# A change to a kernel

A Trainium2 kernel in raw Bass. Each change is traced through the code before it is run; then its result is given, and at the end why.

## The inputs

From the reference program:

~~~python
kernel_name = 'mk_cond_resid_d4_seqx_r2_4bebe5'
~~~

The reference program's inputs, by name, type and shape:

~~~text
x: float32 [32, 128, 2048]
cond_128: float32 [32, 128]
fside_S_0: float32 [128]
L0_cond_W0: float32 [128, 128]
L0_cond_b0: float32 [128]
L0_cond_W1: float32 [128, 128]
L0_cond_b1: float32 [128]
L0_cond_W2: float32 [128, 8]
L0_cond_b2: float32 [8]
L0_cond_weight: float32 [8, 128, 128, 1]
L0_cond_bias_k: float32 [8, 128]
L1_cond_weight: float32 [128, 32, 9]
L1_cond_c_weight: float32 [128, 128]
L2_cond_W0: float32 [128, 128]
L2_cond_b0: float32 [128]
L2_cond_W1: float32 [128, 128]
L2_cond_b1: float32 [128]
L2_cond_W2: float32 [128, 8]
L2_cond_b2: float32 [8]
L2_cond_weight: float32 [8, 128, 128, 1]
L2_cond_bias_k: float32 [8, 128]
L3_cond_W0: float32 [128, 128]
L3_cond_b0: float32 [128]
L3_cond_W1: float32 [128, 128]
L3_cond_b1: float32 [128]
L3_cond_W2: float32 [128, 8]
L3_cond_b2: float32 [8]
L3_cond_weight: float32 [8, 128, 128, 1]
L3_cond_bias_k: float32 [8, 128]
~~~

## The kernel

This version passes the check below. Parts that the changes do not touch are left out, as marked.

~~~python
import itertools
from contextlib import ExitStack
import concourse.bass as bass
from concourse import mybir
F32 = mybir.dt.float32
F32R = mybir.dt.float32r
ALU = mybir.AluOpType
ACT = mybir.ActivationFunctionType
AX_X = mybir.AxisListType.X
P = 128
B = 32
L = 2048
K = 8
PH = 4
G = 4
CG = P // G
T = L // PH
TAPS = 9
SHIFTS = 3
TAPMATS = SHIFTS * PH
NL = 3
OG = 16
NOG = P // OG
HO = OG // G
LANES = 4
MIXES = NL * NOG
BY_SCALAR = [t % 2 == 0 or t in (9, 21) for t in range(MIXES)]
DIAGONAL = OG * (LANES - 1) + HO
DMA = 16
PAIR = 2
QUAD = 4
HALVES = 2
PER = PH // HALVES
YBUFS = 4
CONV_A = 18
LAG = 2
# ... lines 37 to 40 left out
N_ONES = N_B2 + K
NB = NL * B
NET_COLS = N_ONES + NB
def rows(g):
    return slice(CG * g, CG * (g + 1))
def wait(eng, semaphore, value):
    if value > 0:
        eng.wait_ge(semaphore, value)
def cond_resid_kernel(nc, x, net, consts, mix, bias, conv, c_weight, w3, out):
    with ExitStack() as ctx:
        def sb(name, shape, dt=F32):
            return ctx.enter_context(nc.sbuf_tensor(name, shape, dt))
        def sem(name):
            return ctx.enter_context(nc.semaphore(name))
        def two(name, shape, dt=F32):
            return [sb(f"{name}{j}", shape, dt) for j in range(2)]
# ... lines 57 to 59 left out
        x1_hi = two("x1_hi", [P, PH, T + 2], F32R)
        x1_lo = two("x1_lo", [P, PH, T + 2], F32R)
# ... lines 62 to 64 left out
        a0_hi = two("a0_hi", [P, G, P], F32R)
        a0_lo = two("a0_lo", [P, G, P], F32R)
# ... lines 67 to 70 left out
        a0_all = sb("a0_all", [P, B, P])
        m_all = sb("m_all", [P, B, P])
        conv_hi = sb("conv_hi", [P, TAPMATS, P], F32R)
        conv_lo = sb("conv_lo", [P, TAPMATS, P], F32R)
        c0_all = sb("c0_all", [P, B])
        d_all = sb("d_all", [P, G, B])
        e_all = sb("e_all", [P, B])
        consts_sb = sb("consts_sb", [P, P + DIAGONAL + HO + 1 + CG])
        eye_sb, diagonal_sb = consts_sb[:, 0:P], consts_sb[:, P:P + DIAGONAL]
        mask_sb = consts_sb[:, P + DIAGONAL:P + DIAGONAL + HO]
        fside_sb = consts_sb[:, P + DIAGONAL + HO:P + DIAGONAL + HO + 1]
        eye32_sb = consts_sb[:, P + DIAGONAL + HO + 1:]
        a0_dram = nc.dram_tensor("a0_pairs", [B // PAIR, P, PAIR * P], F32).ap()
        d_dram = nc.dram_tensor("d_rows", [P, B], F32).ap()
        m_dram = nc.dram_tensor("m_pairs", [B // PAIR, P, PAIR * P], F32).ap()
        conv_f = sb("conv_f", [P, TAPMATS, P])
        cw_sb = sb("cw_sb", [P, P])
        d_sb = sb("d_sb", [P, B])
        bias_sb = sb("bias_sb", [K, NL, P])
        att3_diag = sb("att3_diag", [K, K, B])
        ones_k = sb("ones_k", [K, P])
        idle_sb = sb("idle_sb", [P, 2 * P], F32R)
# ... lines 93 to 101 left out
        att_t = sb("att_t", [K, NL, B])
# ... lines 103 to 105 left out
        mix_f, mix_diagonal = [], []
# ... lines 107 to 115 left out
        def x_parts(n, h):
            if n == 1:
                return x2_hi[1][:, PER * h:PER * (h + 1)], x2_lo[1][:, PER * h:PER * (h + 1)]
            return x_hi[h][:], x_lo[h][:]
# ... lines 120 to 126 left out
        def banks(name, n):
            return ctx.enter_context(nc.psum_tensor(name, [P, n, T], F32))
        cv_ps = banks("cv_ps", G)
        aux_ps = banks("aux_ps", G)
# ... lines 131 to 140 left out
        e_loaded = sem("e_loaded")
        x_loaded = [sem(f"x_loaded{j}") for j in range(2)]
        x_first = [sem(f"x_first{j}") for j in range(2)]
        a0_rep_loaded = [sem(f"a0_rep_loaded{j}") for j in range(2)]
        m_rep_loaded = [sem(f"m_rep_loaded{j}") for j in range(2)]
        stored = [sem(f"stored{j}") for j in range(YBUFS)]
        a0_saved = [sem(f"a0_saved{j}") for j in range(2)]
        m_saved = [sem(f"m_saved{j}") for j in range(2)]
        chain = sem("chain")
# ... lines 150 to 168 left out
        bias_out = sem("bias_out")
        c2_att_ready = sem("c2_att_ready")
        e_made = sem("e_made")
        e_out = sem("e_out")
        m_made = sem("m_made")
        m_out = sem("m_out")
        zero_cols = sem("zero_cols")
        conv_split = sem("conv_split")
        a0_split = sem("a0_split")
        m_split = sem("m_split")
        x_hi_done = sem("x_hi_done")
        x_lo_done = sem("x_lo_done")
        l0_done = sem("l0_done")
        x1_hi_done = sem("x1_hi_done")
        x1_lo_done = sem("x1_lo_done")
        conv_done = sem("conv_done")
        x2_hi_done = sem("x2_hi_done")
        x2_lo_done = sem("x2_lo_done")
        y_done = sem("y_done")
        y_out = sem("y_out")
        last_out = sem("last_out")
        prep_ps = [cv_ps[:, 2, :], cv_ps[:, 3, :], cv_ps[:, 0, :], cv_ps[:, 1, :]]
        RING = len(prep_ps)
        mix_ps = [*prep_ps, aux_ps[:, 2, :], aux_ps[:, 3, :], aux_ps[:, 0, :]]
        MIX_RING = len(mix_ps)
        def mix_bank(t):
            return mix_ps[t % MIX_RING].rearrange("p (j b o) -> p b j o", j=G, b=B)
        def mix_columns(t):
            layer, u = t // NOG, t % NOG
            to = a0_all if layer == 0 else a23_all[layer - 1]
            return to[:, :, OG * u:OG * (u + 1)].rearrange("p b (j o) -> p b j o", j=G)
        def mix_taken(t):
            return mix_out_a if BY_SCALAR[t] else mix_out_v, sum(by == BY_SCALAR[t] for by in BY_SCALAR[:t + 1])
        h_ps = [[cv_ps[:, h, 0:B]] + [aux_ps[:, 2 * h + n, 0:B] for n in range(NL - 1)] for h in range(2)]
        logits_ps = cv_ps[:, 2, 0:K]
        att_ps = aux_ps[:, 0, 0:NB].rearrange("p (n b) -> p n b", b=B)
        att_t_ps = aux_ps[0:K, 1, 0:NB].rearrange("k (n b) -> k n b", b=B)
        c0_ps, d_ps, c2_ps, e_ps = (aux_ps[:, 1, P + B * i:P + B * (i + 1)] for i in range(4))
        att3_ps = aux_ps[:, 1, 2 * P:2 * P + K * B].rearrange("p (k n) -> p k n", k=K)
        block = ctx.enter_context(nc.Block())
        @block.sync
        def _(sp):
            def load_half(n, h):
                sp.dma_start(x_sb[n % 2][:, PER * h:PER * (h + 1)],
                             x[n, :, PER * h:PER * (h + 1), :]).then_inc(x_first[h], DMA)
            def load(n):
                wait(sp, x_lo_done, HALVES * (n - 1))
                sp.dma_start(x_sb[n % 2][:], x[n]).then_inc(x_loaded[n % 2], DMA)
            def save(src, scratch, first, last, saved):
                sp.dma_start(scratch[first:last].rearrange("q p x -> p q x"),
                             src[:, PAIR * first:PAIR * last, :].rearrange("p (q n) m -> p q (n m)",
                                                                           n=PAIR)).then_inc(saved, DMA)
            def replicate(scratch, dst, loaded, pair, phases):
                for p in phases:
                    sp.dma_start(dst[rows(p), pair % 2].rearrange("c g n m -> c g (n m)"),
                                 scratch[pair].rearrange("(g c) x -> c g x", g=G)).then_inc(loaded[pair % 2], DMA)
            def replicate_a0(pair, phases):
                if pair < B // PAIR:
                    sp.wait_ge(a0_saved[min(pair, 1)], DMA)
                    wait(sp, a0_split, 2 * PAIR * (pair - 1))
                    replicate(a0_dram, a0_rep, a0_rep_loaded, pair, phases)
            def replicate_m(pair, phases):
                if pair < B // PAIR:
                    sp.wait_ge(m_saved[min(PAIR * pair // QUAD, 1)], DMA)
                    wait(sp, m_split, 2 * PAIR * (pair - 1))
                    replicate(m_dram, m_rep, m_rep_loaded, pair, phases)
            def store_phase(n, p):
                k = HALVES * n + p // PER
                done = 2 * (n - (B - 2)) + p // 2 + 1
                if p % 2 == 0:
                    sp.wait_ge(y_out, PH * (B - 2) + done)
                else:
                    sp.wait_ge(last_out, done)
                sp.dma_start(out[n, :, p, :], y_all[:, k % YBUFS, p % PER]).then_inc(stored[k % YBUFS], DMA)
            def store(n, h):
                k = HALVES * n + h
                sp.wait_ge(y_out, PH * n + PER * (h + 1))
                sp.dma_start(out[n, :, PER * h:PER * (h + 1), :], y_all[:, k % YBUFS]).then_inc(stored[k % YBUFS], DMA)
            sp.dma_start(net_sb[:, :N_W1], net[:, :N_W1]).then_inc(net_loaded, DMA)
            sp.dma_start(net_sb[:, N_W1:], net[:, N_W1:]).then_inc(net2_loaded, DMA)
            sp.dma_start(mix_f[0], mix[:, 0]).then_inc(mix_loaded[0], DMA)
            sp.dma_start(consts_sb[:], consts).then_inc(consts_loaded, DMA)
            sp.dma_start(cw_sb[:], c_weight).then_inc(c_weight_loaded, DMA)
            for n in range(1, NL):
                sp.dma_start(mix_f[n], mix[:, n]).then_inc(mix_loaded[n], DMA)
            sp.dma_start(bias_sb[:], bias.rearrange("k (n m) -> k n m", n=NL)).then_inc(bias_loaded, DMA)
            load_half(0, 0)
            load_half(0, 1)
            sp.dma_start(w3_sb, w3.rearrange("p (k m) -> p k m", k=K)).then_inc(e_loaded, DMA)
            sp.dma_start(conv_f[:], conv).then_inc(conv_loaded, DMA)
            sp.wait_ge(d_ready, 1)
            sp.dma_start(d_dram, d_sb[:]).then_inc(d_saved, DMA)
            sp.wait_ge(*mix_taken(NOG - 2))
            sp.wait_ge(*mix_taken(NOG - 1))
            save(a0_all, a0_dram, 0, 1, a0_saved[0])
            replicate_a0(0, range(PH))
            load(1)
            save(a0_all, a0_dram, 1, B // PAIR, a0_saved[1])
            load(2)
            sp.wait_ge(d_saved, DMA)
            for p in range(PH):
                sp.dma_start(d_all[rows(p)], d_dram.rearrange("(g c) b -> c g b", g=G)).then_inc(d_loaded, DMA)
            sp.wait_ge(mix_made, MIXES)
            replicate_a0(1, range(PH))
            sp.wait_ge(m_out, 1)
            save(m_all, m_dram, 0, QUAD // PAIR, m_saved[0])
            sp.wait_ge(e_made, 1)
            sp.wait_ge(bias_out, 1)
            replicate_m(0, range(PH))
            load(3)
            sp.wait_ge(m_out, B // QUAD)
            save(m_all, m_dram, QUAD // PAIR, B // PAIR, m_saved[1])
            for n in range(B):
# ... lines 282 to 295 left out
        def _(pe):
            def hidden(layer, n):
                pe.wait_ge(net2_loaded if layer else net_loaded, DMA)
                if layer:
                    pe.wait_ge(gelus[0], n + 1)
                w, a = (w1_sb[:, n, :], hid0[:, n, :]) if layer else (w0_sb[:, n, :], cond_sb)
                pe.matmul(h_ps[layer][n], w, a, start=True, stop=True).then_inc(h_made[layer], 1)
            def logits():
                pe.matmul(logits_ps[0:NB], ones_sb, b2_sb, start=True, stop=False, skip_group_check=True)
                for n in range(NL):
                    pe.wait_ge(gelus[1], n + 1)
                    mm = pe.matmul(logits_ps[rows(n)], hid1[:, n, :], w2_sb[:, n, :], start=False, stop=True,
                                   skip_group_check=True)
                mm.then_inc(logits_made, 1)
            def attention():
                pe.wait_ge(consts_loaded, DMA)
                pe.wait_ge(shares_ready, 1)
                pe.matmul(att_ps.rearrange("p n b -> p (n b)"), shares[:].rearrange("q c k o -> q (c k o)"),
                          eye_sb[0:NB, 0:NB], start=True, stop=True).then_inc(att_made, 1)
                bias_d()
                pe.matmul(att_t_ps.rearrange("k n b -> k (n b)"), shares[:, 0, :, 0], eye_sb[0:NB, 0:NB], start=True,
                          stop=True).then_inc(att_t_made, 1)
            def fill(n):
                for _ in range(n):
                    pe.matmul(prep_ps[1][:, 0:2 * P], idle_sb[:, 0:P], idle_sb[:], start=True, stop=True)
            def bias_d():
                pe.wait_ge(c_weight_loaded, DMA)
                pe.matmul(d_ps, cw_sb[:], cond_sb, start=True, stop=True)
            def mixtures(c):
                for _ in range(c):
                    yield
                for t in range(c, MIXES, LANES):
                    layer, h = t // NOG, t % NOG // LANES
                    if t % NOG == 0:
                        pe.wait_ge(mix_eyed[layer], 2)
                        pe.wait_ge(spread_ready, layer + 1)
                    if MIX_RING <= t:
                        pe.wait_ge(*mix_taken(t - MIX_RING))
                    elif t == MIX_RING - 1:
                        pe.wait_ge(spread_ready, NL)
                    for j in range(G):
                        mm = pe.matmul(mix_ps[t % MIX_RING][:, P * j:P * (j + 1)], mix_f[layer][rows(c), G * h + j, :],
                                       spread[rows(c), layer].rearrange("p b o -> p (b o)"), start=True, stop=True)
                        if j == G - 1:
                            mm.then_inc(mix_made, 1)
                        yield
            def quad_product(m):
                if m == 0:
                    pe.wait_ge(*mix_taken(MIXES - 2))
                    pe.wait_ge(*mix_taken(MIXES - 1))
                wait(pe, m_out, m + 1 - RING)
                for k in range(QUAD):
                    n = QUAD * m + k
                    mm = pe.matmul(prep_ps[m % RING][:, P * k:P * (k + 1)], a23_all[0][:, n, :],
                                   a23_all[1][:, n, :], start=True, stop=True)
                mm.then_inc(m_made, 1)
            def biases():
                pe.wait_ge(bias_loaded, DMA)
                pe.wait_ge(ones_set, 1)
                pe.wait_ge(att3_diag_ready, 1)
                pe.wait_ge(d_ready, 1)
                pe.matmul(c0_ps, bias_sb[:, 0, :], att_t[:, 0, :], start=True, stop=True)
                pe.matmul(att3_ps.rearrange("p k n -> p (k n)"), ones_k[:], att3_diag[:].rearrange("j k n -> j (k n)"),
                          start=True, stop=True)
                pe.matmul(c2_ps, bias_sb[:, 1, :], att_t[:, 1, :], start=True, stop=True).then_inc(c_made, 1)
            def bias_e(options):
                if 0 in options:
                    pe.wait_ge(e_loaded, DMA)
                    pe.wait_ge(c2_att_ready, 1)
                    for n in range(1, NL):
                        pe.matmul(e_ps, bias_sb[:, n, :], att_t[:, n, :], start=(n == 1), stop=False)
                for k in options:
                    mm = pe.matmul(e_ps, w3_sb[:, k, :], c2_att[:, k, :], start=False, stop=(k == K - 1))
                return mm
            def layer0_steps(n, p):
                if n == 0 and p == 0:
                    pe.wait_ge(e_out, 1)
                pe.wait_ge(a0_split, 2 * (n + 1))
                wait(pe, y_out, PH * (n - 3) + p + 1)
                if n in (1, 2):
                    pe.wait_ge(x1_lo_done, PH * (n - 1) + p + 1)
                i, steps = 0, 3 * G
                for g in range(G):
                    h = g // PER
                    if g % PER == 0:
                        pe.wait_ge(x_lo_done, HALVES * n + h + 1)
                    hi, lo = x_parts(n, h)
                    for w, a in ((a0_hi, hi), (a0_lo, hi), (a0_hi, lo)):
                        mm = pe.matmul(aux_ps[:, p, :], w[n % 2][rows(p), g, :], a[rows(p), g % PER, :],
                                       start=(i == 0), stop=(i == steps - 1))
                        i += 1
                        if i == steps:
                            mm.then_inc(l0_done, 1)
                        yield
            def conv_steps(n, g):
                if n == 0 and g == 0:
                    pe.wait_ge(conv_split, 2)
                    pe.wait_ge(zero_cols, 4)
                    pe.wait_ge(m_out, B // QUAD)
                if g == 0:
                    pe.wait_ge(x1_lo_done, PH * (n + 1))
                wait(pe, x2_lo_done, PH * (n - 1) + g + 1)
                i, steps = 0, 3 * TAPMATS
                for j in range(TAPMATS):
# ... lines 400 to 407 left out
            def out_bank(n, p):
                return (cv_ps if n == B - 1 else aux_ps)[:, p, :]
# ... lines 410 to 432 left out
            def lane(g):
                for _ in range(LAG * g):
                    yield
                for n in range(B - 1):
                    yield from layer0_steps(n + 1, g)
                    conv = conv_steps(n, g)
                    if 0 < n < B - 2:
                        yield from itertools.islice(conv, CONV_A)
                        yield from out_steps(n - 1, g)
                    yield from conv
                yield from out_steps(B - 3, g)
                yield from conv_steps(B - 1, g)
                yield from out_steps(B - 2, g)
                yield from out_steps(B - 1, g)
            def in_turn(quads, steps=None):
                for _ in itertools.count() if steps is None else range(steps):
                    if not sum([next(q, True) is None for q in quads]):
                        break
# ... lines 451 to 453 left out
                hidden(0, n)
            for n in range(NL):
                hidden(1, n)
            logits()
            fill(8)
            attention()
            mixing = [mixtures(c) for c in range(LANES)]
            in_turn(mixing, 3 * G)
            biases()
            in_turn(mixing, 2 * G)
            bias_e(range(0, 4))
            in_turn(mixing)
            bias_e(range(4, K)).then_inc(e_made, 1)
            for m in range(4):
                quad_product(m)
            in_turn([layer0_steps(0, p) for p in range(PH)])
            for m in range(4, B // QUAD):
                quad_product(m)
            in_turn([lane(g) for g in range(G)])
        @block.scalar
        def _(act):
            def gelu(layer, n):
                bias, to = ((b0_sb, hid0), (b1_sb, hid1))[layer]
                act.wait_ge(h_made[layer], n + 1)
                nc.scalar.activation(to[:, n, :], h_ps[layer][n], ACT.Gelu, bias=bias[:, n:n + 1]).then_inc(gelus[layer], 1)
            def mix_evacuate(t):
                act.wait_ge(mix_made, t + 1)
                nc.scalar.activation(mix_columns(t), mix_bank(t), ACT.Identity).then_inc(mix_out_a, 1)
            for layer in range(2):
                for n in range(NL):
                    gelu(layer, n)
            act.wait_ge(logits_less_max, 1)
            nc.scalar.activation(lexp[:], lsub[:], ACT.Exp, accum_out=lsum[:]).then_inc(exp_done, 1)
            def split_second_x_hi(h):
                act.wait_ge(x_loaded[1], DMA)
                act.wait_ge(x_hi_done, HALVES + h)
                nc.scalar.activation(x_parts(1, h)[0], x_sb[1][:, PER * h:PER * (h + 1)],
                                     ACT.Identity).then_inc(x_hi_done, 1)
            def x1_out(n, phases=range(PH)):
                for p in phases:
                    act.wait_ge(l0_done, PH * n + p + 1)
                    nc.scalar.activation(x1_hi[n % 2][:, p, 1:T + 1], aux_ps[:, p, :], ACT.Identity,
                                         bias=c0_all[:, n:n + 1]).then_inc(x1_hi_done, 1)
            def x2_out(n):
                if n == 0:
                    act.wait_ge(d_loaded, PH * DMA)
                for g in range(G):
                    act.wait_ge(conv_done, PH * n + g + 1)
                    nc.scalar.activation(x2_hi[n % 2][:, g, :], cv_ps[:, g, :], ACT.Identity,
                                         bias=d_all[:, g, n:n + 1]).then_inc(x2_hi_done, 1)
            def evacuate_y(n, phases=range(PH)):
                for p in phases:
                    k = HALVES * n + p // PER
                    if p % PER == 0:
                        wait(act, stored[k % YBUFS], DMA * (k // YBUFS))
                    act.wait_ge(y_done, PH * n + p + 1)
                    bank = cv_ps if n == B - 1 else aux_ps
                    nc.scalar.activation(y_all[:, k % YBUFS, p % PER, :], bank[:, p, :], ACT.Identity,
                                         bias=e_all[:, n:n + 1]).then_inc(y_out, 1)
            def m_evacuate(m):
                act.wait_ge(m_made, m + 1)
                nc.scalar.activation(m_all[:, QUAD * m:QUAD * (m + 1), :].rearrange("p n m -> p (n m)"),
                                     prep_ps[m % RING], ACT.Identity).then_inc(m_out, 1)
            for t in range(MIXES):
                if BY_SCALAR[t]:
                    mix_evacuate(t)
            for m in range(3):
                m_evacuate(m)
            split_second_x_hi(0)
            m_evacuate(3)
            split_second_x_hi(1)
            act.wait_ge(bias_out, 1)
            x1_out(0)
            for m in range(4, B // QUAD):
                m_evacuate(m)
            for n in range(B):
                if 0 < n:
                    x2_out(n - 1)
                if n + 1 < B:
                    x1_out(n + 1)
                if n == 1:
                    act.wait_ge(e_out, 1)
                if 0 < n < B - 2:
                    evacuate_y(n - 1)
# ... lines 538 to 542 left out
        def _(pool):
# ... lines 544 to 547 left out
            def add_identity(n):
                pool.wait_ge(mix_loaded[n], DMA)
                for diagonal in mix_diagonal[n]:
                    nc.gpsimd.tensor_tensor(diagonal, diagonal, diagonal_sb.unsqueeze(1).to_broadcast([P, G, DIAGONAL]),
                                            ALU.add).then_inc(mix_eyed[n], 1)
            def split_first_x(h):
                pool.wait_ge(x_first[h], DMA)
                src, (hi, lo) = x_sb[0][:, PER * h:PER * (h + 1)], x_parts(0, h)
                nc.gpsimd.tensor_copy(hi, src).then_inc(x_hi_done, 1)
                pool.wait_ge(x_hi_done, h + 1)
                nc.gpsimd.tensor_tensor(lo, src, hi.bitcast(F32), ALU.subtract).then_inc(x_lo_done, 1)
            def split_a0(n):
                pair = n // PAIR
                src = a0_rep[:, pair % 2, :, n % PAIR, :]
                pool.wait_ge(a0_rep_loaded[pair % 2], DMA * PH * (pair // 2 + 1))
                wait(pool, l0_done, PH * (n - 1))
                nc.gpsimd.tensor_copy(a0_hi[n % 2][:], src).then_inc(a0_split, 1)
                pool.wait_ge(a0_split, 2 * n + 1)
                nc.gpsimd.tensor_tensor(a0_lo[n % 2][:], src, a0_hi[n % 2][:].bitcast(F32),
                                        ALU.subtract).then_inc(a0_split, 1)
            def split_m(n):
                pair = n // PAIR
                src = m_rep[:, pair % 2, :, n % PAIR, :]
                pool.wait_ge(m_rep_loaded[pair % 2], DMA * PH * (pair // 2 + 1))
                wait(pool, y_done, PH * (n - 1))
                nc.gpsimd.tensor_copy(m_hi[n % 2][:], src).then_inc(m_split, 1)
                pool.wait_ge(m_split, 2 * n + 1)
                nc.gpsimd.tensor_tensor(m_lo[n % 2][:], src, m_hi[n % 2][:].bitcast(F32),
                                        ALU.subtract).then_inc(m_split, 1)
            pool.wait_ge(consts_loaded, DMA)
            pool.wait_ge(shares_ready, 1)
            for n in range(1, NL):
                add_identity(n)
            for h in range(HALVES):
                split_first_x(h)
            pool.wait_ge(conv_loaded, DMA)
            for q in range(PH):
                centre = conv_f[:, PH + q, rows(q)]
                nc.gpsimd.tensor_tensor(centre, centre, eye32_sb, ALU.add).then_inc(pool_chain, 1)
            pool.wait_ge(pool_chain, PH)
            nc.gpsimd.tensor_copy(conv_hi[:], conv_f[:]).then_inc(conv_split, 1)
            pool.wait_ge(conv_split, 1)
            nc.gpsimd.tensor_tensor(conv_lo[:], conv_f[:], conv_hi[:].bitcast(F32), ALU.subtract).then_inc(conv_split, 1)
            split_a0(0)
            split_a0(1)
            for n in range(B):
                if n + 2 < B:
                    split_a0(n + 2)
                split_m(n)
        @block.vector
        def _(dve):
            steps = [0]
            def after(ins):
                steps[0] += 1
                ins.then_inc(chain, 1)
                dve.wait_ge(chain, steps[0])
            def mix_evacuate(t):
                dve.wait_ge(mix_made, t + 1)
                nc.vector.tensor_copy(mix_columns(t), mix_bank(t)).then_inc(mix_out_v, 1)
            def split_x_lo(n, h):
                dve.wait_ge(x_hi_done, HALVES * n + h + 1)
                wait(dve, x_lo_done, (HALVES + h) * (n == 1))
                hi, lo = x_parts(n, h)
                nc.vector.tensor_tensor(lo, x_sb[n % 2][:, PER * h:PER * (h + 1)], hi.bitcast(F32),
                                        ALU.subtract).then_inc(x_lo_done, 1)
            def split_x_hi(n, h):
                dve.wait_ge(x_loaded[n % 2], DMA * ((n + 1) // 2 if n % 2 else n // 2))
                wait(dve, l0_done, PH * (n if n > 2 else 1))
                dve.wait_ge(x_hi_done, HALVES * n + h)
                nc.vector.tensor_copy(x_hi[h][:], x_sb[n % 2][:, PER * h:PER * (h + 1)]).then_inc(x_hi_done, 1)
            def split_x(n, h):
                split_x_hi(n, h)
                split_x_lo(n, h)
            def x1_out(n):
                for p in range(PH):
                    dve.wait_ge(x1_hi_done, PH * n + p + 1)
                    nc.vector.scalar_tensor_tensor(x1_lo[n % 2][:, p, 1:T + 1], aux_ps[:, p, :], c0_all[:, n:n + 1],
                                                   x1_hi[n % 2][:, p, 1:T + 1].bitcast(F32), ALU.add,
                                                   ALU.subtract).then_inc(x1_lo_done, 1)
            def x2_out(n):
                if n == 0:
                    dve.wait_ge(d_loaded, PH * DMA)
                for g in range(G):
                    dve.wait_ge(x2_hi_done, PH * n + g + 1)
                    nc.vector.scalar_tensor_tensor(x2_lo[n % 2][:, g, :], cv_ps[:, g, :], d_all[:, g, n:n + 1],
                                                   x2_hi[n % 2][:, g, :].bitcast(F32), ALU.add,
                                                   ALU.subtract).then_inc(x2_lo_done, 1)
            def spread_shares(layer):
                nc.vector.tensor_tensor(spread[:, layer], att_ps[:, layer, :].unsqueeze(2).to_broadcast([P, B, HO]),
                                        mask_sb.unsqueeze(1).to_broadcast([P, B, HO]), ALU.mult).then_inc(spread_ready, 1)
# ... lines 638 to 649 left out
            nc.vector.tensor_scalar(shares[:], lexp[:].unsqueeze(1).unsqueeze(3).to_broadcast([NB, LANES, K, HO]), linv[:],
                                    None, ALU.mult).then_inc(shares_ready, 1)
            dve.wait_ge(att_made, 1)
            for layer in range(NL):
                spread_shares(layer)
            dve.wait_ge(att_t_made, 1)
            nc.vector.tensor_copy(att_t[:], att_t_ps).then_inc(att_t_ready, 1)
            nc.vector.tensor_tensor(att3_diag[:], att_t_ps[:, 2, :].unsqueeze(1).to_broadcast([K, K, B]),
                                    eye_sb[0:K, 0:K].unsqueeze(2).to_broadcast([K, K, B]),
                                    ALU.mult).then_inc(att3_diag_ready, 1)
            nc.vector.tensor_scalar(d_sb[:], d_ps, fside_sb, None, ALU.add).then_inc(d_ready, 1)
            for t in range(2 * LANES):
                if not BY_SCALAR[t]:
                    mix_evacuate(t)
            dve.wait_ge(c_made, 1)
            nc.vector.tensor_copy(c0_all[:], c0_ps).then_inc(bias_out, 1)
            after(nc.vector.tensor_copy(c2_sb[:], c2_ps))
            nc.vector.tensor_tensor(c2_att[:], att3_ps, c2_sb[:].unsqueeze(1).to_broadcast([P, K, B]),
                                    ALU.mult).then_inc(c2_att_ready, 1)
            for t in range(2 * LANES, MIXES):
                if not BY_SCALAR[t]:
                    mix_evacuate(t)
            dve.wait_ge(e_made, 1)
            nc.vector.tensor_copy(e_all[:], e_ps).then_inc(e_out, 1)
            split_x_lo(1, 0)
            split_x_lo(1, 1)
            dve.wait_ge(bias_out, 1)
            x1_out(0)
            split_x(2, 0)
            split_x(2, 1)
            for n in range(B + 1):
                if 0 < n:
                    x2_out(n - 1)
                if n + 1 < B:
# ... lines 684 to 695 left out
_INS = ["x", "net", "consts", "mix", "bias", "conv", "c_weight", "w3"]
def kernel(**inputs):
# ... lines 698 to 702 left out
    def stack(name, axis):
        return np.stack([a[f"{n}_cond_{name}"] for n in layers], axis=axis)
# ... lines 705 to 712 left out
    def by_columns(m):
        return m.reshape(K, 2, LANES, G, HO, P).transpose(2, 0, 4, 1, 3, 5).reshape(P, NOG, P)
    w = [a[f"{n}_cond_weight"][..., 0] for n in layers]
    laid = {
# ... lines 717 to 720 left out
                                                              axis=1),
                                               np.zeros((P - NL, K + NB), np.float32)])], axis=1),
        "consts": np.concatenate([np.eye(P, dtype=np.float32), np.eye(LANES * OG, DIAGONAL, dtype=np.float32).reshape(
                                      LANES, 1, OG, DIAGONAL)[:, :, :HO].repeat(K, 1).reshape(P, DIAGONAL),
                                  np.tile(np.eye(HO, dtype=np.float32), (LANES * K, 1)),
                                  a["fside_S_0"].reshape(P, 1),
                                  np.tile(np.eye(CG, dtype=np.float32), (G, 1))], axis=1),
        "mix": np.stack([by_columns(w[0]), by_columns(w[1].transpose(0, 2, 1)), by_columns(w[2])], axis=1),
        "bias": stack("bias_k", 1).reshape(K, NL * P),
        "w3": w[2].transpose(2, 0, 1).reshape(P, K * P),
        "conv": conv.reshape(P, TAPMATS, P),
        "c_weight": a["L1_cond_c_weight"].T,
    }
    nc = bacc.Bacc("TRN2", target_bir_lowering=False, num_devices=1)
    arrays, args = {}, []
    for name in _INS:
        v = np.ascontiguousarray(laid[name])
        arrays[f"in_{name}_dram"] = v
        args.append(nc.dram_tensor(f"in_{name}_dram", v.shape, mybir.dt.from_np(v.dtype), kind="ExternalInput").ap())
    args.append(nc.dram_tensor("out_dram", (B, P, PH, T), F32, kind="ExternalOutput").ap())
# ... lines 741 to 744 left out
~~~

## The check

Each version is built for the chip and then run in the instruction-level simulator with its race detector on. The run must end, and the outputs must be finite and agree with the reference within bounds. A version can fail by a data race, a semaphore race, a deadlock, NaN or inf, wrong values, a read of memory that it has not written, or a refusal by the build. The simulator fills memory that was never written with NaN and refuses most reads of bytes that still belong to an earlier tile.

## Change 1, to the kernel above

~~~diff
--- before.py
+++ after.py
@@ -24,7 +24,8 @@
 HO = OG // G
 LANES = 4
 MIXES = NL * NOG
-BY_SCALAR = [t % 2 == 0 or t in (9, 21) for t in range(MIXES)]
+BY_SCALAR = [t in (0, 2, 4, 6, 8, 9, 10, 12, 14, 16, 18, 19, 21, 22) for t in range(MIXES)]
+EARLY = 4 * LANES
 DIAGONAL = OG * (LANES - 1) + HO
 DMA = 16
 PAIR = 2
@@ -75,11 +76,12 @@
         c0_all = sb("c0_all", [P, B])
         d_all = sb("d_all", [P, G, B])
         e_all = sb("e_all", [P, B])
-        consts_sb = sb("consts_sb", [P, P + DIAGONAL + HO + 1 + CG])
+        consts_sb = sb("consts_sb", [P, P + DIAGONAL + HO + 1 + P])
         eye_sb, diagonal_sb = consts_sb[:, 0:P], consts_sb[:, P:P + DIAGONAL]
         mask_sb = consts_sb[:, P + DIAGONAL:P + DIAGONAL + HO]
         fside_sb = consts_sb[:, P + DIAGONAL + HO:P + DIAGONAL + HO + 1]
-        eye32_sb = consts_sb[:, P + DIAGONAL + HO + 1:]
+        eyes_sb = consts_sb[:, P + DIAGONAL + HO + 1:]
+        eye32_sb = eyes_sb[:, 0:CG]
         a0_dram = nc.dram_tensor("a0_pairs", [B // PAIR, P, PAIR * P], F32).ap()
         d_dram = nc.dram_tensor("d_rows", [P, B], F32).ap()
         m_dram = nc.dram_tensor("m_pairs", [B // PAIR, P, PAIR * P], F32).ap()
@@ -174,6 +176,8 @@
         m_out = sem("m_out")
         zero_cols = sem("zero_cols")
         conv_split = sem("conv_split")
+        a0_spread = sem("a0_spread")
+        a0_first_hi = sem("a0_first_hi")
         a0_split = sem("a0_split")
         m_split = sem("m_split")
         x_hi_done = sem("x_hi_done")
@@ -187,23 +191,32 @@
         y_done = sem("y_done")
         y_out = sem("y_out")
         last_out = sem("last_out")
-        prep_ps = [cv_ps[:, 2, :], cv_ps[:, 3, :], cv_ps[:, 0, :], cv_ps[:, 1, :]]
+        prep_ps = [cv_ps[:, p, :] for p in (1, 2, 3, 0)]
         RING = len(prep_ps)
-        mix_ps = [*prep_ps, aux_ps[:, 2, :], aux_ps[:, 3, :], aux_ps[:, 0, :]]
+        mix_ps = [aux_ps[:, 2, :], aux_ps[:, 3, :], *(cv_ps[:, g, :] for g in range(G)), aux_ps[:, 0, :]]
         MIX_RING = len(mix_ps)
+        def mix_slot(t):
+            return t if t < EARLY else t + LANES
         def mix_bank(t):
-            return mix_ps[t % MIX_RING].rearrange("p (j b o) -> p b j o", j=G, b=B)
+            return mix_ps[mix_slot(t) % MIX_RING].rearrange("p (j b o) -> p b j o", j=G, b=B)
         def mix_columns(t):
             layer, u = t // NOG, t % NOG
             to = a0_all if layer == 0 else a23_all[layer - 1]
             return to[:, :, OG * u:OG * (u + 1)].rearrange("p b (j o) -> p b j o", j=G)
         def mix_taken(t):
             return mix_out_a if BY_SCALAR[t] else mix_out_v, sum(by == BY_SCALAR[t] for by in BY_SCALAR[:t + 1])
+        def slot_taken(slot):
+            if EARLY <= slot < EARLY + LANES:
+                return a0_split, 2 * PAIR
+            return mix_taken(slot if slot < EARLY else slot - LANES)
+        def l0_bank(n, p):
+            return cv_ps[:, 0, :] if n == 0 and p == PH - 1 else aux_ps[:, p + (n == 0), :]
         h_ps = [[cv_ps[:, h, 0:B]] + [aux_ps[:, 2 * h + n, 0:B] for n in range(NL - 1)] for h in range(2)]
         logits_ps = cv_ps[:, 2, 0:K]
         att_ps = aux_ps[:, 0, 0:NB].rearrange("p (n b) -> p n b", b=B)
         att_t_ps = aux_ps[0:K, 1, 0:NB].rearrange("k (n b) -> k n b", b=B)
-        c0_ps, d_ps, c2_ps, e_ps = (aux_ps[:, 1, P + B * i:P + B * (i + 1)] for i in range(4))
+        c0_ps, d_ps, c2_ps = (aux_ps[:, 1, P + B * i:P + B * (i + 1)] for i in range(3))
+        e_ps = aux_ps[:, 0, 0:B]
         att3_ps = aux_ps[:, 1, 2 * P:2 * P + K * B].rearrange("p (k n) -> p k n", k=K)
         block = ctx.enter_context(nc.Block())
         @block.sync
@@ -224,7 +237,7 @@
                                  scratch[pair].rearrange("(g c) x -> c g x", g=G)).then_inc(loaded[pair % 2], DMA)
             def replicate_a0(pair, phases):
                 if pair < B // PAIR:
-                    sp.wait_ge(a0_saved[min(pair, 1)], DMA)
+                    sp.wait_ge(a0_saved[min(pair - 1, 1)], DMA)
                     wait(sp, a0_split, 2 * PAIR * (pair - 1))
                     replicate(a0_dram, a0_rep, a0_rep_loaded, pair, phases)
             def replicate_m(pair, phases):
@@ -256,15 +269,14 @@
             load_half(0, 1)
             sp.dma_start(w3_sb, w3.rearrange("p (k m) -> p k m", k=K)).then_inc(e_loaded, DMA)
             sp.dma_start(conv_f[:], conv).then_inc(conv_loaded, DMA)
+            load(1)
             sp.wait_ge(d_ready, 1)
             sp.dma_start(d_dram, d_sb[:]).then_inc(d_saved, DMA)
             sp.wait_ge(*mix_taken(NOG - 2))
             sp.wait_ge(*mix_taken(NOG - 1))
-            save(a0_all, a0_dram, 0, 1, a0_saved[0])
-            replicate_a0(0, range(PH))
-            load(1)
-            save(a0_all, a0_dram, 1, B // PAIR, a0_saved[1])
+            save(a0_all, a0_dram, 1, 2, a0_saved[0])
             load(2)
+            save(a0_all, a0_dram, 2, B // PAIR, a0_saved[1])
             sp.wait_ge(d_saved, DMA)
             for p in range(PH):
                 sp.dma_start(d_all[rows(p)], d_dram.rearrange("(g c) b -> c g b", g=G)).then_inc(d_loaded, DMA)
@@ -317,12 +329,14 @@
                           stop=True).then_inc(att_t_made, 1)
             def fill(n):
                 for _ in range(n):
-                    pe.matmul(prep_ps[1][:, 0:2 * P], idle_sb[:, 0:P], idle_sb[:], start=True, stop=True)
+                    pe.matmul(cv_ps[:, 3, 0:2 * P], idle_sb[:, 0:P], idle_sb[:], start=True, stop=True)
             def bias_d():
                 pe.wait_ge(c_weight_loaded, DMA)
                 pe.matmul(d_ps, cw_sb[:], cond_sb, start=True, stop=True)
             def mixtures(c):
                 for _ in range(c):
+                    pe.matmul(mix_ps[c][:, 0:P], idle_sb[rows(c), 0:P].bitcast(F32),
+                              idle_sb[rows(c), P:2 * P].bitcast(F32), start=True, stop=True)
                     yield
                 for t in range(c, MIXES, LANES):
                     layer, h = t // NOG, t % NOG // LANES
@@ -330,19 +344,30 @@
                         pe.wait_ge(mix_eyed[layer], 2)
                         pe.wait_ge(spread_ready, layer + 1)
                     if MIX_RING <= t:
-                        pe.wait_ge(*mix_taken(t - MIX_RING))
+                        pe.wait_ge(*slot_taken(mix_slot(t) - MIX_RING))
                     elif t == MIX_RING - 1:
                         pe.wait_ge(spread_ready, NL)
                     for j in range(G):
-                        mm = pe.matmul(mix_ps[t % MIX_RING][:, P * j:P * (j + 1)], mix_f[layer][rows(c), G * h + j, :],
+                        mm = pe.matmul(mix_ps[mix_slot(t) % MIX_RING][:, P * j:P * (j + 1)], mix_f[layer][rows(c), G * h + j, :],
                                        spread[rows(c), layer].rearrange("p b o -> p (b o)"), start=True, stop=True)
                         if j == G - 1:
                             mm.then_inc(mix_made, 1)
+                        yield
+                    if t + LANES in range(EARLY, EARLY + LANES):
+                        pe.wait_ge(*slot_taken(EARLY + c - MIX_RING))
+                        if c == 0:
+                            pe.wait_ge(*mix_taken(NOG - 2))
+                            pe.wait_ge(*mix_taken(NOG - 1))
+                        pe.matmul(cv_ps[:, c, 0:PAIR * P], eyes_sb[rows(c)],
+                                  a0_all[rows(c), 0:PAIR, :].rearrange("p n m -> p (n m)"), start=True,
+                                  stop=True).then_inc(a0_spread, 1)
                         yield
             def quad_product(m):
                 if m == 0:
                     pe.wait_ge(*mix_taken(MIXES - 2))
                     pe.wait_ge(*mix_taken(MIXES - 1))
+                if m == RING - 1:
+                    pe.wait_ge(x1_lo_done, PH)
                 wait(pe, m_out, m + 1 - RING)
                 for k in range(QUAD):
                     n = QUAD * m + k
@@ -358,22 +383,33 @@
                 pe.matmul(att3_ps.rearrange("p k n -> p (k n)"), ones_k[:], att3_diag[:].rearrange("j k n -> j (k n)"),
                           start=True, stop=True)
                 pe.matmul(c2_ps, bias_sb[:, 1, :], att_t[:, 1, :], start=True, stop=True).then_inc(c_made, 1)
-            def bias_e(options):
-                if 0 in options:
-                    pe.wait_ge(e_loaded, DMA)
-                    pe.wait_ge(c2_att_ready, 1)
-                    for n in range(1, NL):
-                        pe.matmul(e_ps, bias_sb[:, n, :], att_t[:, n, :], start=(n == 1), stop=False)
-                for k in options:
+            def bias_e():
+                pe.wait_ge(e_loaded, DMA)
+                pe.wait_ge(c2_att_ready, 1)
+                pe.wait_ge(*mix_taken(MIXES - 1))
+                for n in range(1, NL):
+                    pe.matmul(e_ps, bias_sb[:, n, :], att_t[:, n, :], start=(n == 1), stop=False)
+                for k in range(K):
                     mm = pe.matmul(e_ps, w3_sb[:, k, :], c2_att[:, k, :], start=False, stop=(k == K - 1))
                 return mm
             def layer0_steps(n, p):
-                if n == 0 and p == 0:
-                    pe.wait_ge(e_out, 1)
-                pe.wait_ge(a0_split, 2 * (n + 1))
-                wait(pe, y_out, PH * (n - 3) + p + 1)
-                if n in (1, 2):
-                    pe.wait_ge(x1_lo_done, PH * (n - 1) + p + 1)
+                if p == 0:
+                    pe.wait_ge(a0_split, 2 * (n + 1))
+                if n == 0:
+                    if p == 0:
+                        pe.wait_ge(bias_out, 1)
+                        pe.wait_ge(c2_att_ready, 1)
+                    else:
+                        pe.wait_ge(*mix_taken(EARLY + p))
+                elif n == 1:
+                    if p == 0:
+                        pe.wait_ge(e_out, 1)
+                    else:
+                        pe.wait_ge(x1_lo_done, p)
+                elif n == 2:
+                    pe.wait_ge(x1_lo_done, PH + p + 1)
+                else:
+                    pe.wait_ge(y_out, PH * (n - 3) + p + 1)
                 i, steps = 0, 3 * G
                 for g in range(G):
                     h = g // PER
@@ -381,7 +417,7 @@
                         pe.wait_ge(x_lo_done, HALVES * n + h + 1)
                     hi, lo = x_parts(n, h)
                     for w, a in ((a0_hi, hi), (a0_lo, hi), (a0_hi, lo)):
-                        mm = pe.matmul(aux_ps[:, p, :], w[n % 2][rows(p), g, :], a[rows(p), g % PER, :],
+                        mm = pe.matmul(l0_bank(n, p), w[n % 2][rows(p), g, :], a[rows(p), g % PER, :],
                                        start=(i == 0), stop=(i == steps - 1))
                         i += 1
                         if i == steps:
@@ -457,17 +493,12 @@
             logits()
             fill(8)
             attention()
-            mixing = [mixtures(c) for c in range(LANES)]
-            in_turn(mixing, 3 * G)
+            mixing = [itertools.chain(mixtures(c), layer0_steps(0, c)) for c in range(LANES)]
+            in_turn(mixing, EARLY)
             biases()
-            in_turn(mixing, 2 * G)
-            bias_e(range(0, 4))
             in_turn(mixing)
-            bias_e(range(4, K)).then_inc(e_made, 1)
-            for m in range(4):
-                quad_product(m)
-            in_turn([layer0_steps(0, p) for p in range(PH)])
-            for m in range(4, B // QUAD):
+            bias_e().then_inc(e_made, 1)
+            for m in range(B // QUAD):
                 quad_product(m)
             in_turn([lane(g) for g in range(G)])
         @block.scalar
@@ -492,7 +523,7 @@
             def x1_out(n, phases=range(PH)):
                 for p in phases:
                     act.wait_ge(l0_done, PH * n + p + 1)
-                    nc.scalar.activation(x1_hi[n % 2][:, p, 1:T + 1], aux_ps[:, p, :], ACT.Identity,
+                    nc.scalar.activation(x1_hi[n % 2][:, p, 1:T + 1], l0_bank(n, p), ACT.Identity,
                                          bias=c0_all[:, n:n + 1]).then_inc(x1_hi_done, 1)
             def x2_out(n):
                 if n == 0:
@@ -514,17 +545,20 @@
                 act.wait_ge(m_made, m + 1)
                 nc.scalar.activation(m_all[:, QUAD * m:QUAD * (m + 1), :].rearrange("p n m -> p (n m)"),
                                      prep_ps[m % RING], ACT.Identity).then_inc(m_out, 1)
-            for t in range(MIXES):
+            for t in range(EARLY):
                 if BY_SCALAR[t]:
                     mix_evacuate(t)
-            for m in range(3):
-                m_evacuate(m)
+            act.wait_ge(a0_spread, LANES)
+            for n in range(PAIR):
+                nc.scalar.activation(a0_hi[n][:], cv_ps[:, :, P * n:P * (n + 1)], ACT.Identity).then_inc(a0_first_hi, 1)
+            for t in range(EARLY, MIXES):
+                if BY_SCALAR[t]:
+                    mix_evacuate(t)
             split_second_x_hi(0)
-            m_evacuate(3)
-            split_second_x_hi(1)
             act.wait_ge(bias_out, 1)
             x1_out(0)
-            for m in range(4, B // QUAD):
+            split_second_x_hi(1)
+            for m in range(B // QUAD):
                 m_evacuate(m)
             for n in range(B):
                 if 0 < n:
@@ -559,8 +593,10 @@
             def split_a0(n):
                 pair = n // PAIR
                 src = a0_rep[:, pair % 2, :, n % PAIR, :]
-                pool.wait_ge(a0_rep_loaded[pair % 2], DMA * PH * (pair // 2 + 1))
-                wait(pool, l0_done, PH * (n - 1))
+                pool.wait_ge(a0_rep_loaded[pair % 2], DMA * PH * ((pair + 1) // 2))
+                if n == PAIR:
+                    pool.wait_ge(a0_split, 2 * PAIR)
+                pool.wait_ge(l0_done, PH * (n - 1))
                 nc.gpsimd.tensor_copy(a0_hi[n % 2][:], src).then_inc(a0_split, 1)
                 pool.wait_ge(a0_split, 2 * n + 1)
                 nc.gpsimd.tensor_tensor(a0_lo[n % 2][:], src, a0_hi[n % 2][:].bitcast(F32),
@@ -588,8 +624,6 @@
             nc.gpsimd.tensor_copy(conv_hi[:], conv_f[:]).then_inc(conv_split, 1)
             pool.wait_ge(conv_split, 1)
             nc.gpsimd.tensor_tensor(conv_lo[:], conv_f[:], conv_hi[:].bitcast(F32), ALU.subtract).then_inc(conv_split, 1)
-            split_a0(0)
-            split_a0(1)
             for n in range(B):
                 if n + 2 < B:
                     split_a0(n + 2)
@@ -621,7 +655,7 @@
             def x1_out(n):
                 for p in range(PH):
                     dve.wait_ge(x1_hi_done, PH * n + p + 1)
-                    nc.vector.scalar_tensor_tensor(x1_lo[n % 2][:, p, 1:T + 1], aux_ps[:, p, :], c0_all[:, n:n + 1],
+                    nc.vector.scalar_tensor_tensor(x1_lo[n % 2][:, p, 1:T + 1], l0_bank(n, p), c0_all[:, n:n + 1],
                                                    x1_hi[n % 2][:, p, 1:T + 1].bitcast(F32), ALU.add,
                                                    ALU.subtract).then_inc(x1_lo_done, 1)
             def x2_out(n):
@@ -658,7 +692,7 @@
                                     eye_sb[0:K, 0:K].unsqueeze(2).to_broadcast([K, K, B]),
                                     ALU.mult).then_inc(att3_diag_ready, 1)
             nc.vector.tensor_scalar(d_sb[:], d_ps, fside_sb, None, ALU.add).then_inc(d_ready, 1)
-            for t in range(2 * LANES):
+            for t in range(EARLY):
                 if not BY_SCALAR[t]:
                     mix_evacuate(t)
             dve.wait_ge(c_made, 1)
@@ -666,15 +700,19 @@
             after(nc.vector.tensor_copy(c2_sb[:], c2_ps))
             nc.vector.tensor_tensor(c2_att[:], att3_ps, c2_sb[:].unsqueeze(1).to_broadcast([P, K, B]),
                                     ALU.mult).then_inc(c2_att_ready, 1)
-            for t in range(2 * LANES, MIXES):
+            for n in range(PAIR):
+                dve.wait_ge(a0_first_hi, n + 1)
+                nc.vector.tensor_tensor(a0_lo[n][:], cv_ps[:, :, P * n:P * (n + 1)], a0_hi[n][:].bitcast(F32),
+                                        ALU.subtract).then_inc(a0_split, 2)
+            for t in range(EARLY, MIXES):
                 if not BY_SCALAR[t]:
                     mix_evacuate(t)
+            split_x_lo(1, 0)
+            dve.wait_ge(bias_out, 1)
+            x1_out(0)
+            split_x_lo(1, 1)
             dve.wait_ge(e_made, 1)
             nc.vector.tensor_copy(e_all[:], e_ps).then_inc(e_out, 1)
-            split_x_lo(1, 0)
-            split_x_lo(1, 1)
-            dve.wait_ge(bias_out, 1)
-            x1_out(0)
             split_x(2, 0)
             split_x(2, 1)
             for n in range(B + 1):
@@ -724,7 +762,7 @@
                                       LANES, 1, OG, DIAGONAL)[:, :, :HO].repeat(K, 1).reshape(P, DIAGONAL),
                                   np.tile(np.eye(HO, dtype=np.float32), (LANES * K, 1)),
                                   a["fside_S_0"].reshape(P, 1),
-                                  np.tile(np.eye(CG, dtype=np.float32), (G, 1))], axis=1),
+                                  np.tile(np.eye(CG, dtype=np.float32), (G, G))], axis=1),
         "mix": np.stack([by_columns(w[0]), by_columns(w[1].transpose(0, 2, 1)), by_columns(w[2])], axis=1),
         "bias": stack("bias_k", 1).reshape(K, NL * P),
         "w3": w[2].transpose(2, 0, 1).reshape(P, K * P),
~~~

### Trace

1. The diff, in order.
- `BY_SCALAR` is relisted and `EARLY = 16` is added.
- `consts_sb` widens from a 32-column tail to a 128-column `eyes_sb`.
- New semaphores are `a0_spread` and `a0_first_hi`.
- `prep_ps` becomes cv1, cv2, cv3, cv0. `mix_ps` becomes aux2, aux3, cv0..cv3, aux0. Helpers `mix_slot`, `slot_taken` and `l0_bank` are added, and `e_ps` moves to aux0.
- Sync: pair 0 is no longer saved or replicated, `load(1)` is earlier, and the saves are 1..2 and 2..16.
- PE: warm-up matmuls, a spread matmul per lane, `layer0_steps(0, c)` chained after mixing, whole `bias_e` after that, then quads.
- ACT makes `a0_hi[0..1]` from cv. DVE makes `a0_lo[0..1]` and raises `a0_split` by 2 each.
- Pool drops `split_a0(0)` and `split_a0(1)`. ACT and DVE tails are reordered. The host tile becomes (G, G).

2. Ring slots. For t=0..15 the slot is t; for t=16..23 it is 20..27. Slots 16..19 modulo 7 are 2,3,4,5, which are cv0..cv3, the banks that `cv_ps[:, c, 0:PAIR * P]` writes. Each waits on `slot_taken(9 + c)`, so `mix_taken(9..12)`, whose banks are also 2..5. t=16 waits slot 13 (aux0), t=17 slot 14 (aux2), t=18 slot 15 (aux3). t=19..22 wait `a0_split` >= 4 for cv0..cv3. t=23 waits slot 20, which is t=16 (aux0). Every reuse has its own reader's wait.

3. Is `mix_made` still in t order? Lane 0 finishes t=0 in round 4, lane 1 t=1 in round 5, lane 0 t=4 in round 8. Lane 0 finishes t=12 in round 16, spreads in 17 and ends t=16 in 21. Lane 3 ends t=15 in 19. The order holds, and each engine evacuates its t ascending, so the counts in `mix_taken` are right.

4. First bank users. Slot 6 (aux0) waits `spread_ready` NL after `att_ps`. The warm-ups of lanes 1, 2, 3 go to aux3, cv0, cv1, old `h_ps` banks whose gelus PE has awaited in `logits()`. `idle_sb` is already read over the same partitions and columns by `fill`, and operands on rows(c) share a row group. The logits in cv2 were read before `shares_ready`.

5. Spread values. `eyes_sb[rows(c)]` is [32,128] with a one where column % 32 equals the row, so bank c gets `a0_all[32c + m % 32]` for every m. That is the layout `replicate` gave: rows(p), then g. The source needs t=0..7. `mix_taken(6)` is ACT count 4 (0,2,4,6) and `mix_taken(7)` is DVE count 4 (1,3,5,7). Lane 0 waits on both and issues before the other lanes. The host columns number 128 on both sides.

6. Do ACT and DVE meet in a bank? ACT issues n=0 then n=1, each over all four cv banks. DVE starts `a0_lo[0]` at `a0_first_hi` >= 1, while ACT may be reading columns 128..255 of the same banks. Both accesses are reads, so no data hazard follows and the bytes read differ. The Trainium skill, in "PSUM — Partial Sum Buffer", says that ScalarE and VectorE reads of one bank and quadrant at once collide on silicon. Whether the simulator's race detector counts read against read is not settled by the lines. This stays a live risk. PE overwrites come only after `a0_split` >= 4, which follows both readers.

7. `a0_split` counting. DVE brings it to 2 and 4. Pool at n=2 waits >= 4, raises it to 5, waits `2 * n + 1` = 5, then reaches 6. The two incrementing engines are ordered. Could `then_inc(a0_split, 2)` be refused? The skill's overview says compute semaphores increment by 1; the same call takes 16 for DMA, and no message shows a refusal, so a small risk remains.

8. Pool and sync trips. Pair 1 waits 64 on loaded[1], pair 2 waits 64 on loaded[0] (its first use now), pair 3 waits 128 on loaded[1]: `(pair + 1) // 2` gives 1, 1, 2; pair 15 gives 8, the eighth odd pair. `a0_saved[min(pair - 1, 1)]` gives saved[0] for pair 1 and saved[1] after. Split n=2 waits `l0_done` >= 4 before overwriting `a0_hi[0]`. Pair 3 replicates after `a0_split` >= 8, when n=2,3 are split. `load(1)` meets an unused `x_sb[1]`.

9. Layer 0, n=0. p=0 in aux1 waits `bias_out` and `c2_att_ready`, after c0, c2 and att3 reads; d was read before `d_ready`. p=1,2,3 in aux2, aux3, cv0 wait t=17, 18, 19, whose slots 21, 22, 23 are those banks. For n=1, p=0 (aux0) waits `e_out`, and p>=1 waits `x1_lo_done` >= p, the reader of the previous tenant. n=2 waits `PH + p + 1`; n=31 waits y(28). The `a0_split` wait only in p=0 holds because lane 0 issues first.

10. `bias_e` in aux0 waits `mix_taken(23)`, the DVE count that also covers its last tenant. t=16 was taken before t=23 was issued. Quads: m=0 in cv1 waits t=22 and t=23; m=3 in cv0 waits `x1_lo_done` >= 4, releasing layer 0 p=3; m=31//4=7 waits `m_out` >= 4.

11. Deadlock walk. DVE evacuates to t=15, then `c_made`. PE runs `biases()` after 16 rounds on waits that precede the evacuations in DVE. ACT reaches `a0_spread` after t=14, which needs no later DVE step than t=11. t=18 needs DVE t=15, issued in round 19. DVE `a0_lo` needs ACT only. ACT x1_out(0) needs `l0_done`, and that precedes quads in PE. DVE x1_out(0) needs ACT only, and `split_x_lo(1, 1)` needs ACT's half 1, just after it. `load(3)` then sees `x_lo_done` 4. No cycle appears.

12. Early writes. `x1_hi[0]` may now be written before `bias_e` reads `w3_sb`. The definition of `w3_sb` is left out; sync still waits `e_made` before `replicate_m(0)` and `mix_made` before `replicate_a0(1)`, so those orders are unchanged. `conv_steps` and `out_steps` are partly left out and untouched.

13. Forecast. Bank handovers, counts and layout close. The riskiest new access is DVE reading cv columns 0..127 beside ACT's n=1 read; its data is closed by `dve.wait_ge(a0_first_hi, n + 1)`, its bank overlap is not. If the check counts reads against reads, it fails as a bank conflict; otherwise a pass is expected.

Verdict before the run: it passes the check (chance of passing: 70 in 100).

### Result

The version failed with a data race.

~~~text
PsumBankConflict: PSUM bank conflict (core 0): DVE READ(cv_ps) and the earlier Activation READ(cv_ps) both use PSUM bank 0, partitions 0-31, and nothing orders them: the earlier instruction is Activation instruction #18 and engine DVE is only synchronized with Activation instructions through #17.
Prior Instruction I-9250 : ACT Activation out=[dt.float32r@a0_hi1_set:[[512, 128], [1, 512]]] in=[dt.float32@cv_ps_set+128:[[2048, 128], [512, 4], [1, 128]], 0, 1, 0] func=ActivationFunctionType.Identity  update:S[a0_first_hi]++1
Current Instruction I-10490 : DVE TensorTensor out=[dt.float32r@a0_lo0_set:[[512, 128], [1, 512]]] in=[dt.float32@cv_ps_set:[[2048, 128], [512, 4], [1, 128]], dt.float32@a0_hi0_set:[[512, 128], [1, 512]]] op=AluOpType.subtract  update:S[a0_split]+=2
~~~

## Trying a fix

Step 6 found it. Activation #18 is the n=1 `a0_hi` read at `cv_ps_set+128`; #17 is n=0, all that DVE's `a0_lo0_set` read has awaited through `a0_first_hi` >= 1. Bank 0, partitions 0-31, is shared. Both ACT reads must finish before DVE starts.

~~~diff
--- before.py
+++ after.py
@@ -702,5 +702,5 @@
                                     ALU.mult).then_inc(c2_att_ready, 1)
             for n in range(PAIR):
-                dve.wait_ge(a0_first_hi, n + 1)
+                dve.wait_ge(a0_first_hi, PAIR)
                 nc.vector.tensor_tensor(a0_lo[n][:], cv_ps[:, :, P * n:P * (n + 1)], a0_hi[n][:].bitcast(F32),
                                         ALU.subtract).then_inc(a0_split, 2)
~~~

`a0_first_hi` reaches 2 only after both ACT reads, so either DVE read of the four banks follows them. ACT needs only `a0_spread` for these, so no cycle arises. Its later mixes in the cv banks wait, through PE, for `a0_split` >= 4, and no count changes. What remains is a hidden second fault: the earlier `load(1)`, `split_second_x_hi(0)` and `x1_out(0)` may touch memory whose placement is left out. Chance of passing: 80 in 100.

The patched version passed the check.

The run confirms that waiting for both ACT reads cures the fault; the patched version was not run on a chip. It gives up only the overlap of DVE's n=0 read with ACT's n=1 read, which was the fault itself, and keeps the spread for both images. In the second trip of DVE's loop the wait is already met. The forecast's doubt about `load(1)`, `split_second_x_hi(0)` and `x1_out(0)` rested on left-out placements; no fault showed there.

## Why change 1 failed

The Trainium skill's "PSUM — Partial Sum Buffer" decides the case: two engines must not access one bank and quadrant at once, reads against reads and disjoint columns included. It measured ScalarE-read with VectorE-read raising `PSUM_COLLISION`, mostly with wrong data. The kernel could meet this on a chip whenever the two reads overlap in time. Before the change, Pool made the first two images' `a0_hi` and `a0_lo` from `a0_rep` in SBUF, so these reads touched no PSUM bank.

The trace in hindsight. Step 6 found the exact pair but left it open: "Whether the simulator's race detector counts read against read is not settled by the lines." Step 13 then forecast a pass. Step 6 is false where it says "Both accesses are reads, so no data hazard follows": the page that it cites measured wrong data for colliding reads, and says to guard by bank × quadrant. The list in the check does not name a PSUM bank conflict, but the result counts one as a data race. The missing order could be read from the code, so the doubt should have weighed towards failure.

Step 11 is also false where it says that reaching `a0_spread` "needs no later DVE step than t=11". Lane 3 spreads in round 20, and PE issues that after t=16's wait on slot 13 (round 18) and t=18's wait on slot 15 (round 20), both DVE counts. No cycle follows, because DVE evacuates t=13 and t=15 before waiting for `c_made`.

Step 7's doubt about an increment of 2 was unfounded: the message prints `S[a0_split]+=2`, and the patched version keeps it and passes.

To carry over. When a change lets two of TensorE, ScalarE and VectorE use the same PSUM bank and quadrant, in a loop or not, check that each access of one engine is ordered before or after each access of the other, since separate columns and read-only access do not exempt the pair.
